# A change to a kernel

A Trainium2 kernel in raw Bass. Each change is traced through the code before it is run; then its result is given, and at the end why.

## The inputs

The reference program's inputs, by name, type and shape:

~~~text
x: float32 [8, 512, 512]
itok_B_0_15: int32 [8]
itok_B_34_63: int32 [8]
fside_Bx16xSxS_0: float32 [8, 16, 512, 512]
itok_B_0_7: int32 [8]
condB_dt: float32 [8]
mask_Bx1xSxS_bk0: bool [8, 1, 512, 512]
L0_cond_down_W: float32 [128, 512]
L0_cond_down_b: float32 [128]
L0_cond_up_W: float32 [512, 128]
L0_cond_up_b: float32 [512]
L0_cond_expert_W: float32 [16, 128, 128]
L0_cond_expert_b: float32 [16, 128]
L0_cond_domain_emb: float32 [16, 128]
L0_cond_ln_gamma: float32 [512]
L0_cond_ln_beta: float32 [512]
L1_cond_W_ada: float32 [512, 1024]
L1_cond_b_ada: float32 [1024]
L1_cond_Wq: float32 [512, 512]
L1_cond_bq: float32 [512]
L1_cond_Wk: float32 [512, 512]
L1_cond_bk: float32 [512]
L1_cond_Wv: float32 [512, 512]
L1_cond_bv: float32 [512]
L1_cond_Wo: float32 [512, 512]
L1_cond_bo: float32 [512]
L1_cond_W1: float32 [512, 2048]
L1_cond_b1: float32 [2048]
L1_cond_W2: float32 [2048, 512]
L1_cond_b2: float32 [512]
L1_cond_g2: float32 [512]
L1_cond_beta2: float32 [512]
L2_cond_Wi: float32 [8, 512, 2048]
L2_cond_bi: float32 [8, 2048]
L2_cond_Wo: float32 [8, 2048, 512]
L2_cond_bo: float32 [8, 512]
L2_cond_gamma: float32 [8, 512]
L2_cond_beta: float32 [8, 512]
L3_cond_A_grid: float32 [2, 512, 512]
L3_cond_B_grid: float32 [3, 512, 512]
~~~

## The kernel

This version passes the check below. Parts that the changes do not touch are left out, as marked.

~~~python
import math
from contextlib import ExitStack
import numpy as np
import concourse.bass as bass
from concourse import mybir
ALU = mybir.AluOpType
ACT = mybir.ActivationFunctionType
F32 = mybir.dt.float32
F16 = mybir.dt.float16
BF16 = mybir.dt.bfloat16
I32 = mybir.dt.int32
U8 = mybir.dt.uint8
LINKS_A = 18
LINKS_B = 134
P = 128
B, S, D = 8, 512, 512
T = S // P
C = D // P
NE0, A = 16, 128
H, HD = 16, 32
G = H // 4
FF = 2048
NF = FF // P
# ... lines 24 to 35 left out
        for key, bank in order:
# ... lines 37 to 55 left out
NR = 3
def pv_parts(u):
    return [(v, kb) for v in range(NQ // 2) for kb in range(T) if 2 * v + 3 + kb // 2 == u]
BESIDE = {0: [("v", 2), ("xT", 0), ("xT", 1)], 1: [("v", 3), ("xT", 2), ("xT", 3)],
          2: [("down",), ("q", 1)], 3: [("expert",), ("k", 1)], 4: [("up", 0), ("up", 1)],
          5: [("R", 0), ("up", 2), ("up", 3)], 6: [("q", 2)], 7: [("k", 2)], 9: [("R", 1)], 10: [("q", 3)],
          11: [("k", 3)], 13: [("R", 2)], 17: [("R", 3)]}
ACT_AFTER = {0: 3, 1: 3, 2: 3, 3: 2, 5: 0, 6: 3, 9: 0, 10: 3, 13: 0, 17: 0}
DVE_AFTER = {4: 2, 5: 2}
ACT_L0 = {8: (("scale0", 0), ("scale0", 1)), 9: (("scale0", 2), ("scale0", 3)),
          13: (("scale1", 0),), 14: (("scale1", 1),), 16: (("scale1", 2), ("scale1", 3))}
DVE_L0 = {5: (("stats0", 0), ("stats0", 1)), 6: (("stats0", 2), ("stats0", 3)),
          10: (("stats1", 0), ("stats1", 1)), 11: (("stats1", 2), ("stats1", 3))}
POOL_L0 = {2: (("up_bias",),), 9: (("rstd", 0),), 10: (("gain0", 0), ("gain0", 1)), 11: (("gain0", 2), ("gain0", 3)),
           14: (("rstd", 1),)}
OF_THIS = ("q", "k", "v", "R")
def attention_slots(final):
    order, ring = [], 0
    for u in range(SLOTS_ALL):
        if u < NQ:
            order += [(("S", u, i), i) for i in range(4)]
        for v, kb in pv_parts(u):
            if v % 2 == 0 and kb == 0:
                order.append((("ctx", v // 2), 7))
        keys = [("T", u - 2, 3)] if 1 < u <= NQ + 1 else []
        keys += [key for key in BESIDE.get(u, []) if not final or key[0] in OF_THIS] + ([("T", u - 1, i) for i in range(3)] if 0 < u <= NQ else [])
        for key in keys:
            order.append((key, 4 + ring % 3))
# ... lines 84 to 89 stand in the diff
    w2 = [(a["W2"][k * P:(k + 2) * P, :].rearrange("(k p) n -> p k n", p=P), k) for k in range(0, NF, 2)]
    return w1[:C] + w2[:2] + w1[C:C + 2] + w2[2:3] + w1[C + 2:] + w2[3:]
def staged(stage, late, i, at):
    v = stage[:, i, :] if i < C else late[:, i - C, :] if i < NS else stage[:, i - NS + 2, :]
    return v if isinstance(at, tuple) else v.rearrange("p (k n) -> p k n", k=2)
def staged_in(stage_in, i):
    if i < NS:
        return stage_in[i], 16
    return stage_in[(2, 3, NS, 0)[i - NS]], 32
def vectors(a, cols):
    return [(cols["g2"][:, :], a["g2"].partition_broadcast(P)), (cols["beta2"][:, :], a["beta2"].partition_broadcast(P)),
            (cols["b1"][:, :], a["b1"]), (cols["dt"][:, :], a["dt"].partition_broadcast(P)),
            (cols["b2"][:, :], a["b2"].partition_broadcast(P)), (cols["idx"][:, :], a["idx2"].rearrange("(o b) -> o b", o=1))]
def attention_order(final):
    order = [(("q", 0), 4), (("k", 0), 5), (("v", 0), 6), (("v", 1), 7)]
    order += attention_slots(final)
    order += [(("x1T", c), 4 + c) for c in range(C)]
    return order + [(("wo", t), t) for t in range(T)]
def is_final(it):
    return isinstance(it, int)
def attention_pass(nc, a, ada_rows, x2_dram, sh):
    stage, late, stage_in, cols, cols_in = sh["stage"], sh["late"], sh["stage_in"], sh["cols"], sh["cols_in"]
    x1T, x1T_split, w_hi, w_split, x2_out = sh["hT"], sh["hT_split"], sh["w_hi"], sh["w_split"], sh["x2_out"]
    banks = Banks(attention_order(False), ("ctx",))
    banks_final = Banks(attention_order(True), ("ctx",), attention_order(False))
    with ExitStack() as ctx:
        def sb(name, shape, dt):
            return ctx.enter_context(nc.sbuf_tensor(name, shape, dt))
        def sem(name):
            return ctx.enter_context(nc.semaphore(name))
# ... lines 120 to 140 left out
        xT = [sb(f"xT_{h}", [P, C, S], F16) for h in ("hi", "lo")]
        q32 = sh["w1_words"][:, 12:16, :]
        k32 = sb("k32", [P, C, S], F32)
        v32 = sb("v32", [P, T, D], F32)
        mask_raw = sb("mask_raw", [P, T, S], U8)
        mask_add = sb("mask_add", [P, T, S], BF16)
        NB = 6
        USES = [len(range(n, 2 * H, NB)) for n in range(NB)]
        bias = stage[:, :, :].rearrange("p n (h s) -> p n h s", h=2)
        tiles = sh["w1_words"][:, 0:4 * NR, :]
        nmax = sb("nmax", [P, 2, 4], F32)
        rsum = sb("rsum", [P, T, H], F32)
        rinv = sb("rinv", [P, T, 4], F32)
        rinv_x = sb("rinv_x", [P, T, P], F32)
        rinv_T = sb("rinv_T", [P, S], F32)
        ctx32 = sb("ctx32", [P, S], F32)
        pT = late[:, :, :].rearrange("p (v i) (t q) -> p v i t q", v=2, t=T)
        hid32 = rinv_T
        hT = [ctx32[:, h * D // 2:(h + 1) * D // 2].bitcast(F16) for h in range(2)]
        RAWS = [tiles[:, 8, :], tiles[:, 9, :]]
        RAWS += [tiles[:, 4 * i:4 * i + 4, :].rearrange("p t s -> p (t s)") for i in range(2)]
        RAWS += [pT[:, 0, 2 * i:2 * i + 2, :, :].rearrange("p i t q -> p (i t q)") for i in range(2)]
        x2t = tiles[:, 1:2 * T:2, :]
        steps_i = sb("steps_i", [P, B], I32)
        steps = sb("steps", [P, B], F32)
        freq = sb("freq", [P, 2], F32)
        ang = sb("ang", [P, C, B], F32)
        turns = sb("turns", [P, C, B], F32)
        emb = sb("emb", [P, C, B], F32)
        w_ada = bias[:, 0:4, :, :].rearrange("p n t s -> p n (t s)")
        b_ada = x1[0:1, 0:2, :].rearrange("p t d -> p (t d)")
        ones_row = sb("ones_row", [1, B], F32)
        rows = x1[0:B, 2:4, :].rearrange("p t d -> p (t d)")
        stats = sb("stats", [P, T, 6], F32)
        mv = sb("mv", [P, T, 2], F32)
        var = sb("var", [P, T], F32)
# ... lines 177 to 183 stand in the diff
        vec_later_in = sem("vec_later_in")
        dom_in = sem("dom_in")
        dom_clipped = sem("dom_clipped")
        ident_set = sem("ident_set")
        weights_split = sem("weights_split")
        x_in = sem("x_in")
        mask_in = sem("mask_in")
        expert_in = sem("expert_in")
        ada_in = sem("ada_in")
        bias_in = [sem(f"bias{i}_in") for i in range(NB)]
        mask_ready = sem("mask_ready")
        expert_ready = sem("expert_ready")
        x_hi = sem("x_hi")
        x1_hi = sem("x1_hi")
        stats_ready = sem("stats_ready")
        first_full = sem("first_tiles_full")
        weights_hi = sem("weights_hi")
        hid_ready = sem("hid_ready")
        steps_in = sem("steps_in")
        w_ada_in = sem("w_ada_in")
        angles_reduced = sem("angles_reduced")
        emb_ready = sem("emb_ready")
        ada_full = sem("ada_full")
        rows_ready = sem("ada_rows_ready")
        rows_out = sem("ada_rows_out")
        pool_chain = sem("pool_chain")
        pool_carrier = sem("pool_wait_carrier")
        xT_split = sem("xT_split")
# ... lines 212 to 238 left out
        block = ctx.enter_context(nc.Block())
        BEGUN = {"vector": (pT_ready[0], ctx_ready, scored, ctx_split),
                 "scalar": (x2_out, prob_ready, pT_ready[1], v32_ready), "tensor": (pv_done,)}
        base = {s: 1 for sems in BEGUN.values() for s in sems}
        base |= {xT_split: C, hid_ready: 2, y_ready: T, x1T_split: C, x2_ready: T}
        def begin(eng, name):
            for s in BEGUN[name]:
                eng.sem_inc(s, 1)
        def read_by(key):
            name, k = key[0], key[-1] if len(key) > 1 else 0
            return {"xT": (xT_split, C, k), "down": (hid_ready, 2, 0), "expert": (hid_ready, 2, 1),
                    "up": (y_ready, T, k), "x1T": (x1T_split, C, k), "q": (q32_ready, C, k),
                    "k": (k32_ready, C, k), "v": (v32_ready, T, k), "S": (scored, H * T, k),
                    "T": (pT_ready[k // 2], H * T // 2, k % 2), "R": (rinv_T_ready, G, k),
                    "ctx": (ctx_ready, G, k), "wo": (x2_ready, T, k)}[name]
        def place(it, key):
            return (banks_final if is_final(it) else banks).place[key]
        def claim(pe, it, key):
            bank, _, last = place(it, key)
            signal, per, k = read_by(last)
            if last[0] == "S":
# ... lines 260 to 262 left out
            first = (banks_final if is_final(it) else banks).first[key]
            pe.wait_ge(signal, base.get(signal, 0) + it * per + (0 if first else k + 1))
            return psum[bank]
        def arrived(eng, it, key):
            bank, before, _ = place(it, key)
            eng.wait_ge(full[bank], it * banks.uses[bank] + before + 1)
            return psum[bank]
        def full_of(it, key):
            return full[place(it, key)[0]]
        def beside(it, u):
            return [key for key in BESIDE.get(u, []) if not is_final(it) or key[0] in OF_THIS]
        FIRST = [("xT", c) for c in range(C)] + [("down",), ("expert",)] + [("up", t) for t in range(T)]
        FIRST += [("x1T", c) for c in range(C)]
        FIRST_BANK = {key: i if i < 6 else i - 6 for i, key in enumerate(FIRST)}
        def before_it(it):
            return 0 if it is None else it + 1
        def l0_tile(eng, it, key):
            if it is None:
                eng.wait_ge(first_full, FIRST.index(key) + 1)
                return psum[FIRST_BANK[key]]
# ... lines 283 to 293 left out
        def _(sp):
# ... lines 295 to 334 left out
            for dst, src in vectors(a, cols):
                sp.dma_start(dst, src).then_inc(cols_in, 16)
            def sequence(it):
# ... lines 338 to 344 left out
                if is_final(it):
                    sp.wait_ge(x2_out, 1 + 64)
                else:
                    nxt = (it + 1) % B
                    sp.wait_ge(x1_hi, it * C + C)
                    sp.sem_inc(sp_carrier, 1)
                    load_expert(bass.ds(nxt, 1))
                for t in range(T):
                    sp.wait_ge(x1b_ready, it * T + t + 1)
                    sp.sem_inc(sp_carrier, 1)
                    if is_final(it):
# ... lines 356 to 358 left out
                if not is_final(it):
# ... lines 360 to 370 left out
            for i in range(C):
                sp.dma_start(staged(stage, late, i, pieces[i][1]), pieces[i][0]).then_inc(stage_in[i], 16)
            sp.wait_ge(x2_out, 1 + 64)
            sp.dma_start(stage[:, C:C + 2, :].rearrange("p n (h s) -> p (n h) s", h=2),
                         x2_dram[0].rearrange("(t p) d -> p t d", p=P)).then_inc(stage_in[NS], 16)
            sp.wait_ge(pv_done, 1 + B * (NQ // 2))
            for i in range(C, NS):
                sp.dma_start(staged(stage, late, i, pieces[i][1]), pieces[i][0]).then_inc(stage_in[i], 16)
        @block.gpsimd
        def _(pool):
# ... lines 381 to 393 left out
            def rstd_of_norm(base, q, which):
                def link(ins):
                    pool_link(base, ins)
                    pool.sem_inc(pool_carrier, 1)
                pool.wait_ge(stats_ready, q * (2 * T) + (which + 1) * T)
                pool.sem_inc(pool_carrier, 1)
# ... lines 400 to 410 left out
            def gain(it, base, which, t):
                q = before_it(it)
                times, plus = ((ln_g[:, :], ln_b[:, :]), (ada[:, 0, :], ada[:, 1, :]))[which]
                if is_final(it):
                    times, plus = cols["g2"][:, :], cols["beta2"][:, :]
# ... lines 416 to 422 left out
            def sequence(it):
# ... lines 424 to 431 left out
                for u in range(NQ):
                    n = 2 * u
                    pool.wait_ge(bias_in[n % NB], (it * USES[n % NB] + n // NB + 1) * 16)
                    pool.tensor_tensor(bias[:, n % NB, :, :], bias[:, n % NB, :, :],
                                       mask_add[:, u % T, :].unsqueeze(1).to_broadcast([P, 2, S]), ALU.add).then_inc(masked, 1)
                    for part in POOL_L0.get(u, ()):
                        if part[0] == "up_bias" and not is_final(it):
                            up_bias(it)
                        if part[0] == "rstd" and not (is_final(it) and part[1]):
# ... lines 441 to 443 left out
                if is_final(it):
# ... lines 445 to 450 left out
            pool.wait_ge(cols_in, 16 * len(cols))
            sequence(B - 1)
        @block.tensor
        def _(pe):
            begin(pe, "tensor")
            pe.wait_ge(ident_set, 3)
            def three(out, w, x, first, last):
                pe.matmul(out, w[0], x[0], start=first, stop=False)
                pe.matmul(out, w[0], x[1], start=False, stop=False)
                return pe.matmul(out, w[1], x[0], start=False, stop=last)
            def transposes(bank, c):
                for t in range(T):
                    mm = pe.transpose(bank[:, t * P:(t + 1) * P], xin[:, t, c * P:(c + 1) * P], ident[:, :])
                return mm
            def l0_products(it, key):
                q = before_it(it)
                name, i = key[0], key[-1]
                bank = psum[FIRST_BANK[key]] if it is None else claim(pe, it, key)
                if name == "xT":
                    pe.wait_ge(x_in, q * 64 + 64)
                    mm = transposes(bank, i)
                if name == "x1T":
                    pe.wait_ge(ln0_ready if is_final(it) else x1_ready, q * T + T)
                    mm = transposes(bank, i)
                if name == "down":
                    pe.wait_ge(xT_split, q * C + C)
                    for c in range(C):
                        mm = three(bank[:, :], [w[:, c, :] for w in wdown], [x[:, c, :] for x in xT], c == 0, c == C - 1)
                if name == "expert":
                    pe.wait_ge(expert_ready, q + 1)
                    pe.wait_ge(g_split, q + 1)
                    mm = three(bank[:, :], [w[:, :] for w in wexp], hT, True, True)
                if name == "up":
                    pe.wait_ge(e_split, q + 1)
                    mm = three(bank[:, :], [x[:, i * P:(i + 1) * P] for x in hT], [w[:, :] for w in wup], True, True)
                mm.then_inc(first_full if it is None else full_of(it, key), 1)
            def spin(bank, n):
                for _ in range(n):
                    pe.matmul(psum[bank][:, 0:P], ident_bf[:, :], ident_bf[:, :], start=True, stop=True)
            SPINS = {("xT", 0): 64, ("down",): 38, ("expert",): 50, ("up", 0): 26}
# ... lines 491 to 497 left out
            for i in range(2):
                for c in range(C):
                    pe.matmul(psum[6 + i][0:B, :], emb[:, c, :], w_ada[:, c, i * D:(i + 1) * D], start=(c == 0), stop=False)
                pe.wait_ge(ident_set, 4)
                pe.matmul(psum[6 + i][0:B, :], ones_row[:, :], b_ada[:, i * D:(i + 1) * D], start=False, stop=True)\
# ... lines 503 to 506 left out
            for t in range(T):
# ... lines 508 to 510 left out
                for c in range(C):
                    mm = pe.transpose(psum[FIRST_BANK[("x1T", c)]][:, t * P:(t + 1) * P], xin[:, t, c * P:(c + 1) * P],
                                      ident[:, :])
                    if t == T - 1:
                        mm.then_inc(first_full, 1)
            spin(0, 38)
            pe.wait_ge(weights_split, 3)
            def sequence(it):
                def project(key):
# ... lines 520 to 523 left out
                    if key == ("q", 0):
                        for c in range(C):
                            pe.wait_ge(x1_hi, it * C + c + 1)
                            for w in wq:
                                pe.matmul(bank[:, :], w[:, c, 0:P], x1T[0][:, c, :], start=c == 0 and w is wq[0], stop=False)
                        for c in range(C):
                            pe.wait_ge(x1T_split, it * C + c + 1)
                            mm = pe.matmul(bank[:, :], wq[0][:, c, 0:P], x1T[1][:, c, :], start=False, stop=c == C - 1)
                        mm.then_inc(full_of(it, key), 1)
                        return
                    for c in range(C):
                        if name == "v":
                            w, x = [p[:, c, m * P:(m + 1) * P] for p in x1T], [p[:, c, :] for p in wv]
                        else:
                            w = [p[:, c, m * P:(m + 1) * P] for p in (wq if name == "q" else wk)]
                            x = [p[:, c, :] for p in x1T]
                        mm = three(bank[:, :], w, x, c == 0, c == C - 1)
                    mm.then_inc(full_of(it, key), 1)
                def spread(g):
                    bank = claim(pe, it, ("R", g))
                    pe.wait_ge(rinv_ready, it * G + g + 1)
                    for t in range(T):
                        mm = pe.transpose(bank[:, t * P:(t + 1) * P], rinv_x[:, t, :], ident[:, :])
                    mm.then_inc(full_of(it, ("R", g)), 1)
                def scores(u):
# ... lines 549 to 554 left out
                    for i in range(4):
                        bank = claim(pe, it, ("S", u, i))
                        if i >= 2:
                            pe.matmul(bank[:, :], ident_bf[:, :], mask_add[:, j, :], start=True, stop=False)
                    for i in range(4):
                        rows = slice(HD * i, HD * i + HD)
                        pe.matmul(psum[i][:, :], q32[rows, g, j * P:(j + 1) * P], k32[rows, g, :],
                                  start=i < 2, stop=True).then_inc(full[i], 1)
                def values(v, kb):
                    g = v // 2
                    if kb == 0:
                        if v % 2 == 0:
                            claim(pe, it, ("ctx", g))
# ... lines 568 to 570 left out
                    cols = slice((v % 2) * 2 * P, (v % 2) * 2 * P + 2 * P)
                    for i in range(4):
                        h = 4 * g + i
                        mm = pe.matmul(psum[7][HD * i:HD * i + HD, cols], v32[:, kb, h * HD:(h + 1) * HD],
                                       pT[:, v % 2, i, kb, :], start=kb == 0, stop=kb == T - 1)
                    if kb == T - 1:
                        mm.then_inc(pv_done, 1)
                def turn(u, i):
                    pe.wait_ge(prob_ready, 1 + it * HT + 4 * u + i + 1)
                    bank = claim(pe, it, ("T", u, i))
                    for t in range(T):
                        mm = pe.transpose(bank[:, t * P:(t + 1) * P], tiles[:, 4 * (u % NR) + i, t * P:(t + 1) * P],
                                          ident[:, :])
                    mm.then_inc(full_of(it, ("T", u, i)), 1)
                def out_products(c):
# ... lines 586 to 588 left out
                    for t in range(T):
                        if c == 0:
                            claim(pe, it, ("wo", t))
                        mm = three(psum[t][:, :], [x[:, c, t * P:(t + 1) * P] for x in xT],
                                   [p[:, c, :] for p in wo], c == 0, c == C - 1)
                        if c == C - 1:
                            mm.then_inc(full_of(it, ("wo", t)), 1)
                for key in (("q", 0), ("k", 0), ("v", 0), ("v", 1)):
                    project(key)
                for u in range(SLOTS_ALL):
                    if u < NQ:
                        scores(u)
                    if 1 < u <= NQ + 1:
                        turn(u - 2, 3)
                    for key in beside(it, u):
                        if key[0] in ("q", "k", "v"):
                            project(key)
                        elif key[0] == "R":
                            spread(key[1])
                        else:
                            l0_products(it, key)
                    if 0 < u <= NQ:
                        turn(u - 1, 0)
                        turn(u - 1, 1)
                    if u == NQ + 1:
                        out_products(0)
                        out_products(1)
                    for v, kb in pv_parts(u):
                        values(v, kb)
                    if 0 < u <= NQ:
                        turn(u - 1, 2)
                for c in range(C):
# ... lines 621 to 626 stand in the diff
        @block.scalar
        def _(act):
            begin(act, "scalar")
            def l0_part(it, key):
                q = before_it(it)
                if key[0] == "xT":
                    bank = l0_tile(act, it, key)
                    act.activation(xT[0][:, key[1], :], bank[:, :], ACT.Copy).then_inc(x_hi, 1)
                if key[0] == "x1T":
                    bank = l0_tile(act, it, key)
                    act.activation(x1T[0][:, key[1], :], bank[:, :], ACT.Copy).then_inc(x1_hi, 1)
                if key[0] == "down":
                    bank = l0_tile(act, it, key)
                    act.activation(hid32[:, :], bank[:, :], ACT.Gelu, scale=1.0 / WS, bias=down_b[:, :])\
                        .then_inc(hid_ready, 1)
                if key[0] == "expert":
                    act.wait_ge(expert_ready, q + 1)
                    act.wait_ge(g_split, q + 1)
                    bank = l0_tile(act, it, key)
                    act.activation(hid32[:, :], bank[:, :], ACT.Identity, scale=1.0 / WS, bias=exp_bias[:, :])\
                        .then_inc(hid_ready, 1)
                if key[0] in ("scale0", "scale1"):
                    which, t = int(key[0] == "scale1"), key[1]
                    act.wait_ge(rstd_ready, q * 2 + which + 1)
                    act.activation(xin[:, t, :], xin[:, t, :], ACT.Identity, scale=rstd[:, t:t + 1],
                                   bias=shift[:, t:t + 1]).then_inc(scaled1 if which else scaled0, 1)
            def weight_hi(i):
# ... lines 654 to 672 left out
            for i, plus in ((0, 1.0), (1, 0.0)):
                act.wait_ge(ada_full, i + 1)
                act.activation(rows[:, i * D:(i + 1) * D], psum[6 + i][0:B, :], ACT.Identity, bias=plus).then_inc(rows_ready, 1)
            weight_hi(5)
            for c in range(C):
                l0_part(None, ("x1T", c))
            def sequence(it):
                def take(key):
# ... lines 681 to 688 left out
                    elif name == "R":
                        bank = arrived(act, it, key)
                        act.wait_ge(ctx_ready, 1 + it * G + m)
                        if not is_final(it):
# ... lines 693 to 707 left out
                for u in range(SLOTS_ALL):
# ... lines 709 to 722 left out
                    for part in ACT_L0.get(u, ()):
                        if part[0] == "scale0" or not is_final(it):
# ... lines 725 to 728 left out
                for c in range(2):
                    l0_part(it, ("x1T", c))
                context_hi(G - 1)
                for c in range(2, C):
                    l0_part(it, ("x1T", c))
                if is_final(it):
                    for i in range(C):
                        act.wait_ge(stage_in[i], 16)
                        act.activation(sh["w1"][0][:, i, 0:2 * D], stage[:, i, :], ACT.Copy, scale=WS).then_inc(w_hi, 1)
                for t in range(T):
                    act.wait_ge(x2_ready, T + it * T + t + 1)
                    act.dma_start(x2_dram[it, t * P:(t + 1) * P, :], x2t[:, t, :]).then_inc(x2_out, 16)
# ... lines 741 to 744 left out
        def _(dve):
# ... lines 746 to 753 left out
            dve.sem_inc(x2_ready, T)
# ... lines 755 to 783 left out
            def l0_part(link, it, part):
# ... lines 785 to 797 left out
                if name == "xT":
                    bank = psum[FIRST_BANK[part] if it is None else place(it, part)[0]]
                    dve.wait_ge(x_hi, q * C + i + 1)
                    dve.tensor_tensor(xT[1][:, i, :], bank[:, :], xT[0][:, i, :], ALU.subtract).then_inc(xT_split, 1)
                if name in ("g", "e"):
                    dve.wait_ge(hid_ready, q * 2 + (1 if name == "g" else 2))
                    link(dve.tensor_copy(hT[0], hid32[:, :]))
                    dve.tensor_tensor(hT[1], hid32[:, :], hT[0], ALU.subtract)\
                        .then_inc(g_split if name == "g" else e_split, 1)
                if name == "y":
                    bank = l0_tile(dve, it, ("up", i))
# ... lines 809 to 811 left out
                if name in ("stats0", "stats1"):
                    if is_final(it):
# ... lines 814 to 817 left out
                    dve.sem_inc(carrier, 1)
                    dve.bn_aggr(mv[:, i, :], stats[:, i, :]).then_inc(stats_ready, 1)
                if name == "x1T":
                    bank = psum[FIRST_BANK[part] if it is None else place(it, part)[0]]
                    dve.wait_ge(x1_hi, q * C + i + 1)
                    dve.tensor_tensor(x1T[1][:, i, :], bank[:, :], x1T[0][:, i, :], ALU.subtract).then_inc(x1T_split, 1)
# ... lines 824 to 834 left out
            def stats_first(ready):
# ... lines 836 to 840 left out
                dve.sem_inc(carrier, 1)
                for t in range(T):
                    dve.bn_aggr(mv[:, t, :], stats[:, t, :]).then_inc(stats_ready, 1)
            def rstd_first(which):
                dve.wait_ge(stats_ready, which * T + T)
                dve.sem_inc(carrier, 1)
                link(dve.tensor_scalar(var[:, :], mv[:, :, 1], 1e-5, None, ALU.add))
                rsqrt_steps(dve, link, var[:, :], rstd[:, :], newt[:, :], rstd[:, :].bitcast(I32), var[:, :].bitcast(I32))
                dve.sem_inc(rstd_ready, 1)
            def norm_first(which, tiles):
                times, plus = ((ln_g[:, :], ln_b[:, :]), (ada[:, 0, :], ada[:, 1, :]))[which]
                for t in tiles:
# ... lines 853 to 855 left out
                    dve.sem_inc((scaled0, scaled1)[which], 1)
# ... lines 857 to 872 left out
            for c in range(C):
                l0_part(link, None, ("x1T", c))
# ... lines 875 to 877 left out
            def sequence(it):
# ... lines 879 to 882 left out
                def take(key):
# ... lines 884 to 888 left out
                    part = {"xT": ("xT", m), "down": ("g",), "expert": ("e",), "up": ("y", m)}.get(name)
                    if part:
                        l0_part(link, it, part)
                def context(g):
# ... lines 893 to 895 left out
                    dve.tensor_tensor(ctx32[:, :], psum[7][:, :], rinv_T[:, :], ALU.mult).then_inc(ctx_ready, 1)
# ... lines 897 to 903 left out
                if not is_final(it):
                    l0_part(link, it, ("expert_weights",))
                for u in range(SLOTS_ALL):
                    if u == 0:
                        dve.wait_ge(x2_out, 1 + it * 64)
                    for i in range(5):
# ... lines 910 to 913 left out
                        if i < 4 and u < NQ:
                            half = n // 2
                            bank = arrived(dve, it, ("S", u, i))
# ... lines 917 to 920 left out
                            dve.sem_inc(carrier, 1)
# ... lines 922 to 943 left out
                    for part in DVE_L0.get(u, ()):
                        if part[0] == "stats0" or not is_final(it):
                            l0_part(link, it, part)
                for c in range(2):
                    l0_part(link, it, ("x1T", c))
                context_lo(G - 1)
                for c in range(2, C):
                    l0_part(link, it, ("x1T", c))
                if is_final(it):
                    for i in range(C):
                        dve.wait_ge(w_hi, i + 1)
                        dve.scalar_tensor_tensor(out=sh["w1"][1][:, i, 0:2 * D], in0=stage[:, i, :], scalar=WS,
                                                 in1=sh["w1"][0][:, i, 0:2 * D], op0=ALU.mult, op1=ALU.subtract).then_inc(w_split, 1)
# ... lines 957 to 974 left out
def ffn_pass(nc, a, x2_dram, out, sh):
    stage, late, stage_in, cols, cols_in = sh["stage"], sh["late"], sh["stage_in"], sh["cols"], sh["cols_in"]
    w1, xT, w_hi, w_split = sh["w1"], sh["hT"], sh["w_hi"], sh["w_split"]
# ... lines 978 to 982 left out
    for n in range(STEPS):
# ... lines 984 to 987 left out
        in_ring(("up", n))
# ... lines 989 to 993 left out
    with ExitStack() as ctx:
        def sb(name, shape, dt):
            return ctx.enter_context(nc.sbuf_tensor(name, shape, dt))
        def sem(name):
            return ctx.enter_context(nc.semaphore(name))
        w2 = [sb(f"w2_{h}", [P, NF, D], F16) for h in ("hi", "lo")]
        wl = [sb(f"wl_{h}", [P, NW, 2 * D], F16) for h in ("hi", "lo")]
        raw = stage[:, 0:2, :]
        prod = stage[:, 2:4, :].rearrange("p n (h d) -> p (n h) d", h=2)
        tmp, outt = (stage[:, i, :].rearrange("p (h d) -> p h d", h=2) for i in (4, 5))
        x2_first = stage[:, C:C + 2, :].rearrange("p n (h d) -> p (n h) d", h=2)
        ident = sb("ident2", [P, P], F32)
        dmat = sb("dmat", [P, 10, P], F16)
        bi = sb("bi", [P, NF], F32)
        g2, beta2, b2, b1, dt, idx = (cols[n] for n in ("g2", "beta2", "b2", "b1", "dt", "idx"))
        l2_rows = sb("l2_rows", [P, 3, D], F32)
        x2n, x2 = (late[:, i:i + 2, :].rearrange("p n (h d) -> p (n h) d", h=2) for i in (0, 2))
        h2 = sb("h2", [P, T, D], F32)
        f = sb("f", [P, T, D], F32)
        g32 = sb("g32", [P, 2, S], F32)
        gT = [sb(f"g2T_{h}", [P, 4, S], F16) for h in ("hi", "lo")]
        grid = sb("grid", [P, 3, D], F32)
        halo_w = sb("halo_w", [8, P], F16)
        halo = sb("halo", [8, T, D], F16)
        vsp, msp = ([late[:, i + j, :].bitcast(F16).rearrange("p (t d) -> p t d", t=T) for j in range(2)] for i in (4, 6))
        edge = sb("edge", [P, 4], F32)
        last_grid = [w.rearrange("p c f -> p (c f)").bitcast(F32).rearrange("p (h t d) -> p h t d", h=2, t=T)[:, half, :, :]
                     for w in (w1[0][:, :, :], w1[1][:, :, :]) for half in range(2)] + [prod[:, :, :]]
        last_prod = [w[:, :, :].rearrange("p k d -> p (k d)").bitcast(F32) for w in w2]
        last_ghost = sb("last_ghost", [P, 6], F32)
        half_id, minus_half_id, minus_id = (x2[:, 0, i * P:(i + 1) * P] for i in range(3))
        stats = sb("stats2", [P, T, 6], F32)
        mv = sb("mv2", [P, T, 2], F32)
# ... lines 1027 to 1033 stand in the diff
        halo_in = sem("halo_in")
        ident_set = sem("ffn_ident_set")
        zeroed = sem("zeroed")
        x2_in = sem("x2_in")
        rows_in = sem("rows_in")
        chunk_in = [sem(f"chunk{i}_in") for i in range(2)]
        chunk_hi = sem("chunk_hi")
        chunk_split = sem("chunk_split")
        alpha_in = sem("alpha_grids_in")
        beta_in = sem("beta_grids_in")
        hi_done = sem("ffn_hi_done")
        h2T_split = sem("h2T_split")
        x3T_split = sem("x3T_split")
        gelu_ready = sem("gelu_ready")
        g_split = sem("ffn_g_split")
        down_done = sem("down_done")
        acc_full = sem("acc_full")
        x3_ready = sem("x3_ready")
        x3b_ready = sem("x3b_ready")
        r_ready = sem("r_ready")
        x2b_ready = sem("x2b_ready")
        h2_ready = sem("h2_ready")
        f_ready = sem("f_ready")
        alpha_prod = sem("alpha_prod")
        v_ready = sem("v_ready")
        grid_hi = sem("grid_hi")
        alpha_done = sem("alpha_done")
        beta_prod = sem("beta_prod")
# ... lines 1062 to 1077 left out
        block = ctx.enter_context(nc.Block())
# ... lines 1079 to 1081 left out
        def begin(eng, name):
            for s in BEGUN[name]:
                eng.sem_inc(s, 1)
        def is_first(it):
            return isinstance(it, int) and it == 0
        def claim(pe, it, key):
            bank, _, last = banks.place[key]
            k = last[1]
            signal, per = {"h2T": (h2T_split, C), "x3T": (x3T_split, C), "up": (gelu_ready, STEPS),
                           "L3": (sum_ready, T)}[last[0]]
            if last[0] == "L3":
                if not is_first(it) and not banks.first[key]:
                    pe.wait_ge(signal, base[signal] + (it - 1) * per + k + 1)
                elif not is_first(it):
                    pe.wait_ge(signal, base[signal] + (it - 1) * per)
            elif not is_first(it) or not banks.first[key] or signal in base:
                pe.wait_ge(signal, base.get(signal, 0) + it * per + (0 if banks.first[key] else k + 1))
            return psum[bank]
        def arrived(eng, it, key):
            bank, before, _ = banks.place[key]
            eng.wait_ge(full[bank], it * banks.uses[bank] + before + 1)
            return psum[bank]
        def full_of(key):
            return full[banks.place[key][0]]
# ... lines 1106 to 1108 left out
        for i, (src, at) in enumerate(weight_pieces(a)):
            if isinstance(at, tuple):
                width = slice(at[1] * 1024, (at[1] + 1) * 1024)
                PIECES.append((src, staged(stage, late, i, at), w1[0][:, at[0], width], w1[1][:, at[0], width]))
            else:
                PIECE_OF_ROW[at] = i
                PIECES.append((src, staged(stage, late, i, at), w2[0][:, at:at + 2, :], w2[1][:, at:at + 2, :]))
        HALF_OF_W1 = 1 + max(i for i, (_, at) in enumerate(weight_pieces(a)) if isinstance(at, tuple))
# ... lines 1117 to 1133 left out
        def _(sp):
            for i in range(NS, len(PIECES)):
                if i < NS + 2:
                    sp.wait_ge(w_split, i - NS + 3)
                else:
                    sp.wait_ge(x2b_ready, T)
                signal, _ = staged_in(stage_in, i)
# ... lines 1141 to 1144 left out
            def sequence(it):
                e = sp.value_load(idx[0:1, 0:1] if is_first(it) else idx[0:1, bass.ds(it, 1)], min_val=0, max_val=NE2 - 1)
# ... lines 1147 to 1149 left out
                def load_rows():
                    if not is_first(it):
# ... lines 1152 to 1154 left out
                def load_next_x2():
                    sp.wait_ge(x2b_ready, it * T + T)
                    if is_first(it):
                        sp.wait_ge(w_split, C + 2)
# ... lines 1159 to 1168 left out
                if not is_first(it):
# ... lines 1170 to 1202 left out
        def _(pool):
# ... lines 1204 to 1209 left out
            pool.wait_ge(cols_in, 16 * len(cols))
            pool.wait_ge(stage_in[NS], 16)
            pool.wait_ge(w_split, 2 * C)
            for t in range(T):
                move_x2(pool, x2_first, t)
            def sequence(it):
                if not is_first(it):
# ... lines 1217 to 1233 left out
        def stencil(pe, bank, t, rows_beside, begins=True):
            terms = []
            for m, parts in ((0, vsp), (5, msp)):
                diag = m + (0 if t == 0 else 2 if t == T - 1 else 1)
                for blk, tt in ((diag, t), (m + 3, t - 1), (m + 4, t + 1)):
                    if 0 <= tt < T and not (rows_beside and tt != t):
                        terms += [(dmat[:, blk, :], part[:, tt, :]) for part in parts]
            if rows_beside:
                terms.append((halo_w[:, :], halo[:, t, :]))
            for i, (w, x) in enumerate(terms):
                mm = pe.matmul(bank[:, :], w, x, start=begins and i == 0, stop=(i == len(terms) - 1))
            return mm
        def last_views(t):
            v = last_prod[t % 2]
            ext = [v[:, i * (D + 2):(i + 1) * (D + 2)] for i in range(3)]
            plain = [v[:, 3 * (D + 2) + i * D:3 * (D + 2) + (i + 1) * D] for i in range(2)]
            return ext, plain
        @block.tensor
        def _(pe):
            def three(out, w, x, first, last):
                pe.matmul(out, w[0], x[0], start=first, stop=False)
                pe.matmul(out, w[0], x[1], start=False, stop=False)
                return pe.matmul(out, w[1], x[0], start=False, stop=last)
            def h2_transposes(bank, c):
                for t in range(T):
                    mm = pe.transpose(bank[:, t * P:(t + 1) * P], h2[:, t, c * P:(c + 1) * P], ident[:, :])
                return mm
# ... lines 1261 to 1270 stand in the diff
                        if n % NF == 0:
                            if n:
                                pe.wait_ge(x3T_split, it * C + c + 1)
                            elif not is_first(it):
                                pe.wait_ge(h2T_split, it * C)
                        w = [x[:, c, k * P:(k + 1) * P] for x in w1] if n < NF else \
                            [x[:, k % NW, c * P:(c + 1) * P] for x in wl]
                        mm = three(bank[:, :], w, [x[:, c, :] for x in xT], c == 0, c == C - 1)
                    mm.then_inc(full_of(("up", n)), 1)
                def down(n):
                    k = n % NF
                    if is_first(it) and n in PIECE_OF_ROW:
                        pe.wait_ge(w_split, PIECE_OF_ROW[n] + 1)
                    pe.wait_ge(g_split, 1 + it * STEPS + n + 1)
                    w = [x[:, k, :] for x in w2] if n < NF else [x[:, k % NW, D:2 * D] for x in wl]
                    for t in range(T):
                        if n == 0 and t == 0:
                            pe.wait_ge(r_ready, 1 + it * T)
                        mm = three(psum[t][:, :], [x[:, n % 4, t * P:(t + 1) * P] for x in gT], w, k == 0, k == NF - 1)
                        if k == NF - 1:
                            mm.then_inc(acc_full, 1)
                    if k < NF - 1:
                        mm.then_inc(down_done, 1)
                def run_stencil(t):
                    bank = claim(pe, it, ("L3", t))
                    if is_first(it):
                        pe.sem_inc(full_of(("L3", t)), 1)
# ... lines 1298 to 1302 left out
                    stencil(pe, bank, t, True).then_inc(full_of(("L3", t)), 1)
                for half in range(2):
                    if half:
                        if is_first(it):
                            pe.wait_ge(ident_set, 2)
                        run_stencil(0)
                        for t in range(T):
                            pe.wait_ge(x3_ready, it * T + T)
                            for c in range(C):
                                mm = pe.transpose(psum[c][:, t * P:(t + 1) * P], x2[:, t, c * P:(c + 1) * P], ident[:, :])
                                if t == T - 1:
                                    mm.then_inc(full_of(("x3T", c)), 1)
                        run_stencil(1)
                    for n in range(half * NF, half * NF + NF):
                        up(n)
# ... lines 1318 to 1321 left out
                    if half:
                        pe.wait_ge(h2_ready, it * T + T)
                        for c in range(C):
                            h2_transposes(claim(pe, it, ("h2T", c)), c).then_inc(full_of(("h2T", c)), 1)
# ... lines 1326 to 1330 left out
            def last_stencil(t):
                pe.wait_ge(last_split, min(T, t + 2))
                stencil(pe, psum[t], t, False, False).then_inc(full[t], 1)
            pe.wait_ge(r_ready, 1 + B * T)
            pe.wait_ge(last_id_ready, 3)
            for t in range(T):
# ... lines 1337 to 1340 left out
                for i, (w, x) in enumerate(terms):
                    mm = pe.matmul(psum[t][:, :], w, x, start=i == 0, stop=False)
                mm.then_inc(last_beta_read, 1)
# ... lines 1344 to 1358 left out
        def _(act):
            begin(act, "scalar")
            def piece_hi(i):
                _, src, hi, _ = PIECES[i]
                act.wait_ge(*staged_in(stage_in, i))
                act.activation(hi, src, ACT.Copy, scale=WS).then_inc(w_hi, 1)
            act.wait_ge(cols_in, 16 * len(cols))
            def sequence(it):
# ... lines 1367 to 1370 left out
                for n in range(STEPS):
# ... lines 1372 to 1375 left out
                    bank = arrived(act, it, ("up", n))
# ... lines 1377 to 1380 left out
                    if is_first(it):
                        if n == 1:
                            act.wait_ge(sh["x2_out"], 1 + B * 64)
# ... lines 1384 to 1392 left out
                    if n in ALPHA and not is_first(it):
                        alpha_hi(act, prev, ALPHA.index(n))
                    if n in SUM and not is_first(it):
# ... lines 1396 to 1412 left out
        def _(dve):
# ... lines 1414 to 1422 left out
            def norm_stats(link, src, tiles):
# ... lines 1424 to 1426 left out
                dve.sem_inc(carrier, 1)
# ... lines 1428 to 1497 left out
            dve.wait_ge(cols_in, 16 * len(cols))
            dve.tensor_scalar(idx[:, :], idx[:, :], 0, NE2 - 1, ALU.max, ALU.min).then_inc(idx_clipped, 1)
            def piece_lo(i):
                _, src, hi, lo = PIECES[i]
                dve.wait_ge(w_hi, i + 1)
                dve.scalar_tensor_tensor(out=lo, in0=src, scalar=WS, in1=hi, op0=ALU.mult, op1=ALU.subtract).then_inc(w_split, 1)
            def sequence(it, link):
                prev = it - 1
                def lo_of(key, k, c, signal):
                    dve.wait_ge(hi_done, it * 2 * C + k + 1)
                    dve.tensor_tensor(xT[1][:, c, :], psum[banks.place[key][0]][:, :], xT[0][:, c, :], ALU.subtract)\
                        .then_inc(signal, 1)
                for n in range(STEPS):
                    if n == NF:
                        for t in range(T):
                            dve.wait_ge(acc_full, it * 2 * T + t + 1)
                            dve.wait_ge(x2b_ready, it * T + t + 1)
                            dve.scalar_tensor_tensor(out=x2[:, t, :], in0=psum[t][:, :], scalar=1.0 / WS,
# ... lines 1516 to 1518 left out
                    if n in SUM and not is_first(it):
# ... lines 1520 to 1526 left out
                    if is_first(it):
# ... lines 1528 to 1535 left out
                    if not is_first(it):
# ... lines 1537 to 1551 left out
                for t in range(T):
                    dve.wait_ge(acc_full, it * 2 * T + T + t + 1)
                    dve.wait_ge(x3b_ready, it * T + t + 1)
                    dve.scalar_tensor_tensor(out=f[:, t, :], in0=psum[t][:, :], scalar=1.0 / WS, in1=x2[:, t, :],
# ... lines 1556 to 1596 left out
                mark(dve.tensor_tensor(m0, last_grid[0][:, t, :], x, ALU.mult))
                w = tmp[:, 0, :]
                link(dve.tensor_tensor(w, m1[:, 2:D + 2], m1[:, 0:D], ALU.subtract))
                dve.scalar_tensor_tensor(out=w, in0=w, scalar=0.5, in1=m0, op0=ALU.mult, op1=ALU.subtract)\
                    .then_inc(last_w_ready, 1)
                dve.wait_ge(last_m2_hi, t + 1)
                dve.tensor_tensor(msp[1][:, t, :], m2, msp[0][:, t, :], ALU.subtract)
                dve.wait_ge(last_w_hi, t + 1)
                dve.tensor_tensor(vsp[1][:, t, :], w, vsp[0][:, t, :], ALU.subtract).then_inc(last_split, 1)
            for t in range(T + 2):
                if t < T:
                    last_products(t)
                if t >= 2:
                    dve.wait_ge(full[t - 2], B + 1)
                    dve.wait_ge(out_ready, 1 + (B - 1) * T + t - 2)
                    dve.scalar_tensor_tensor(out=tmp[:, 1, :], in0=psum[t - 2][:, :], scalar=dt[:, B - 1:B],
                                             in1=f[:, t - 2, :], op0=ALU.mult, op1=ALU.add).then_inc(step_ready, 1)
def four_layers(nc, a, out):
    ada_rows = nc.dram_tensor("ada_rows", (B, 2 * D), F32).ap()
    x2 = nc.dram_tensor("x2_rows", (B, S, D), F32).ap()
    with ExitStack() as ctx:
        stage = ctx.enter_context(nc.sbuf_tensor("stage", [P, 6, 2 * D], F32))
        late = ctx.enter_context(nc.sbuf_tensor("late", [P, 8, 2 * D], F32))
        shapes = [(n, [P, D], F32) for n in ("g2", "beta2", "b2")] + [("b1", [P, NF], F32), ("dt", [P, B], F32), ("idx", [1, B], I32)]
        cols = {n: ctx.enter_context(nc.sbuf_tensor(n, shape, dtype)) for n, shape, dtype in shapes}
        stage_in = [ctx.enter_context(nc.semaphore(f"stage{i}_in")) for i in range(NS + 1)]
        w1_words = ctx.enter_context(nc.sbuf_tensor("w1_words", [P, 16, D], F32))
# ... lines 1624 to 1631 stand in the diff
def stencil_blocks():
    d1, d2 = np.zeros((S, S)), np.zeros((S, S))
    for i in range(1, S - 1):
        d1[i, i - 1:i + 2] = -0.5, 0, 0.5
        d2[i, i - 1:i + 2] = 0.5, -1, 0.5
    d1[0, :3] = -1.5, 2, -0.5
    d1[-1, -3:] = 0.5, -2, 1.5
    d2[0, :4] = 1, -2.5, 2, -0.5
    d2[-1, -4:] = -0.5, 2, -2.5, 1
    cut = [m[i * P:(i + 1) * P, j * P:(j + 1) * P].T
           for m in (d1, d2) for i, j in ((0, 0), (1, 1), (T - 1, T - 1), (1, 0), (1, 2))]
    return np.stack(cut, 1).astype(np.float16)
def halo_weights():
    w = np.zeros((8, P), np.float16)
    w[:, 0][:4] = -0.5, -0.5, 0.5, 0.5
    w[4:, P - 1] = 0.5
    return w
def laid_out(inputs):
    w = {n: np.ascontiguousarray(np.asarray(v)) for n, v in inputs.items()}
    col = lambda v: v.reshape(-1, P).T
    half = D // 2
    a = {
        "x": w["x"], "dom": w["itok_B_0_15"], "steps": w["itok_B_34_63"], "idx2": w["itok_B_0_7"],
        "dt": w["condB_dt"], "bias": w["fside_Bx16xSxS_0"], "mask": w["mask_Bx1xSxS_bk0"][:, 0],
        "freqs": col(np.exp(np.arange(half, dtype=np.float32) * np.float32(-math.log(10000.0) / (half - 1)))),
        "dmat": stencil_blocks(), "halo": halo_weights(),
        "exp_WT": w["L0_cond_expert_W"].transpose(0, 2, 1),
        "exp_vec": np.stack([w["L0_cond_expert_b"], w["L0_cond_domain_emb"]], -1),
# ... lines 1660 to 1675 left out
def kernel(**inputs):
# ... lines 1677 to 1682 left out
    out = nc.dram_tensor("out", (B, S, D), F32, kind="ExternalOutput").ap()
    four_layers(nc, a, out)
    return run_bass_kernel_spmd(nc, [arrays], core_ids=[0]).results[0]["out"]
~~~

## The check

Each version is built for the chip and then run in the instruction-level simulator with its race detector on. The run must end, and the outputs must be finite and agree with the reference within bounds. A version can fail by a data race, a semaphore race, a deadlock, NaN or inf, wrong values, a read of memory that it has not written, or a refusal by the build. The simulator fills memory that was never written with NaN and refuses most reads of bytes that still belong to an earlier tile. The race detector takes semaphore waits and drains, with what follows from them, as order. Queue order serves between TensorE's matmuls and transposes, except in the row-tile case below; on another engine it does not order a compute instruction's write after an earlier compute instruction's read, whatever the distance. It also counts as data races, when nothing orders them, two engines on one PSUM bank and 32-partition quadrant, reads included; two matmuls from different row tiles of one tiling mode into one bank and quadrant; and two Pool instructions in which different Q7 cores both read or both write the same 16 partitions, the cores being counted from each operand's start partition. A wait on an engine's compute instruction covers its earlier compute instructions. Most reads of SBUF or PSUM bytes last written under another tensor's name are refused, padding included.

## Change 1, to the kernel above

~~~diff
--- before.py
+++ after.py
@@ -84,6 +84,7 @@
             ring += 1
     return order
 NS = 12
+AHEAD = 4
 PIECE_AT = {0: (4, 5), **{n: (n + 5,) for n in range(1, 11)}}
 def weight_pieces(a):
     w1 = [(a["W1"][c * P:(c + 1) * P, half * 1024:(half + 1) * 1024], (c, half)) for half in range(2) for c in range(C)]
@@ -177,7 +178,7 @@
         rstd = sb("rstd", [P, T], F32)
         shift = sb("shift", [P, T], F32)
         newt = sb("newt", [P, T], F32)
-        psum = [ctx.enter_context(nc.psum_tensor(f"bank{i}", [P, S], F32)) for i in range(8)]
+        psum = sh["psum"]
         full = [sem(f"bank{i}_full") for i in range(8)]
         raw_in = [sem(f"raw{i}_in") for i in range(6)]
         vec_in = sem("vec_in")
@@ -621,6 +622,15 @@
                     l0_products(it, ("x1T", c))
                 out_products(2)
                 out_products(3)
+                if is_final(it):
+                    for n in range(AHEAD):
+                        for c in range(C):
+                            if n == 0:
+                                pe.wait_ge(x1T_split, (it + 2) * C)
+                                pe.wait_ge(w_split, c + 1)
+                            mm = three(psum[4 + n][:, :], [w[:, c, n * P:(n + 1) * P] for w in sh["w1"]],
+                                       [x[:, c, :] for x in x1T], c == 0, c == C - 1)
+                        mm.then_inc(sh["ups_ahead"], 1)
             with pe.Fori(0, B - 1) as it:
                 sequence(it)
             sequence(B - 1)
@@ -1027,7 +1037,7 @@
         var = sb("var2", [P, T], F32)
         rstd = sb("rstd2", [P, T], F32)
         newt = sb("newt2", [P, T], F32)
-        psum = [ctx.enter_context(nc.psum_tensor(f"ffn_bank{i}", [P, S], F32)) for i in range(8)]
+        psum = sh["psum"]
         full = [sem(f"ffn_bank{i}_full") for i in range(8)]
         idx_clipped = sem("idx_clipped")
         dmat_in = sem("dmat_in")
@@ -1261,10 +1271,14 @@
             pe.wait_ge(sh["hT_split"], (B + 1) * C)
             def sequence(it):
                 def up(n):
+                    if is_first(it) and n < AHEAD:
+                        pe.wait_ge(sh["ups_ahead"], n + 1)
+                        pe.sem_inc(full_of(("up", n)), 1)
+                        return
                     bank = claim(pe, it, ("up", n))
                     k = n % NF
-                    if is_first(it) and n in (0, NF // 2):
-                        pe.wait_ge(w_split, C if n == 0 else HALF_OF_W1)
+                    if is_first(it) and n == NF // 2:
+                        pe.wait_ge(w_split, HALF_OF_W1)
                     if n >= NF:
                         pe.wait_ge(chunk_split, 1 + it * NF + k + 1)
                     for c in range(C):
@@ -1624,8 +1638,9 @@
         w1 = [w1_words[:, 8 * i:8 * i + 8, :].rearrange("p n d -> p (n d)").bitcast(F16).rearrange("p (c f) -> p c f", c=C)
               for i in range(2)]
         hT = [ctx.enter_context(nc.sbuf_tensor(f"hT_{h}", [P, C, S], F16)) for h in ("hi", "lo")]
-        sh = {"stage": stage, "late": late, "cols": cols, "w1_words": w1_words, "w1": w1, "hT": hT, "stage_in": stage_in}
-        for n in ("cols_in", "hT_split", "w_hi", "w_split", "x2_out"):
+        psum = [ctx.enter_context(nc.psum_tensor(f"bank{i}", [P, S], F32)) for i in range(8)]
+        sh = {"psum": psum, "stage": stage, "late": late, "cols": cols, "w1_words": w1_words, "w1": w1, "hT": hT, "stage_in": stage_in}
+        for n in ("cols_in", "hT_split", "w_hi", "w_split", "x2_out", "ups_ahead"):
             sh[n] = ctx.enter_context(nc.semaphore(n))
         attention_pass(nc, a, ada_rows, x2, sh)
         ffn_pass(nc, a, x2, out, sh)
~~~

### Trace

1. Hunks in order.
 - `AHEAD = 4`: a module constant.
 - Attention `psum = sh["psum"]`: eight banks, `[P, S]` F32, no longer allocated in this pass.
 - Attention PE tail, final iteration only: four groups into `psum[4 + n]`, reading `sh["w1"]` and `x1T`, with waits on `x1T_split` and `w_split` and increments of `ups_ahead`.
 - FFN `psum = sh["psum"]`: replaces the `ffn_bank{i}` tensors.
 - FFN `up(n)`: n = 0..3 of the first iteration become a wait, a `sem_inc` and a return. The `w_split >= C` wait at n = 0 goes.
 - `four_layers`: allocates `bank0..7` and `ups_ahead`, and adds both to `sh`.

2. Allocation. Eight tensors of 512 F32 are 2 KiB per partition each, which is all of PSUM. Both passes formerly allocated eight in turn; now there is one set for both. Nothing is allocated twice, since both old list comprehensions are replaced. The FFN reads results under the name `bank4..7` through the same handles that the attention PE wrote. The rule on bytes last written under another name is met. SBUF does not grow, and one semaphore is added.

3. Does the added block read a complete, correct weight piece? `w1_words` has 16 rows of 512 F32. `w1[0]` takes rows 0..7 and `w1[1]` rows 8..15, each seen as F16 `[P, 4, 2048]`. The final ACT loop writes `sh["w1"][0][:, i, 0:2 * D]`, columns 0..1023 of chunk i, in word row 2i. DVE writes the low part in word row 8 + 2i after `dve.wait_ge(w_hi, i + 1)`, then increments `w_split`. The new reads are columns n*128 to n*128+127: 0..127 at n = 0, 384..511 at n = 3, all inside 0..1023. At n = 0 the PE waits for `w_split` 1, 2, 3, 4 as c goes 0..3, each before reading chunk c. DVE's low part follows ACT's high part through `w_hi`, so one wait covers both. For n = 1..3 all four chunks are already awaited.

4. Can those weight rows be overwritten while the PE reads them? `x2t = tiles[:, 1:2 * T:2, :]` is word rows 1, 3, 5, 7. The new reads use rows 0, 2, 4, 6 and 8, 10, 12, 14, so writing `x2t` is disjoint. In the FFN, half-1 pieces go to columns 1024..2047, the odd rows. `last_grid` overlays the weights only for the last stencil, when later PE increments cover these matmuls. No overlap in time is shown.

5. The activation operand. `x1T` is `sh["hT"]`, and `x1T_split` is `sh["hT_split"]`. The prologue's `l0_part(None, ("x1T", c))` gives C = 4 increments, and each of B = 8 iterations gives 4 more. After it = 0 the total is 8, after it = 3 it is 20, after it = 7 it is 36. The new wait is `(it + 2) * C` with it = 7, which is 36, equal to the FFN's `(B + 1) * C`. Too low or unreachable? Neither: 36 is exactly the total, all from DVE. DVE waits on `x1_hi` before each subtract, so the high halves are covered too. The F16 stationary `[128, 128]` and moving `[128, 512]` operands are legal, with 512 output columns in one bank.

6. Are banks 4..7 free when the new groups start? `attention_order` puts `("x1T", c)` in bank 4 + c, so these are the last tenants; `wo` sits in banks 0..3. ACT reads bank 4 + c for the high part, and DVE reads it after `x1_hi`, then increments `x1T_split`. The wait for 36 precedes every write to banks 4..7, so both readers have finished. Older tenants (`T`, `R`, projections, and `ctx` in bank 7) had to be released before the x1T claims. ACT and DVE work on `wo` touches banks 0..3 only, so no bank is shared across engines.

7. Accumulation. The Trainium skill's PSUM page says `first_mm` clears the written bits of the bank and quadrants written, and that later matmuls without it add. Each group starts at c == 0 with `start=True`, runs 4 × 3 = 12 matmuls, and has its bank to itself. The same products, in the same order, are what the old `up(n)` issued: `w1[:, c, k*P:(k+1)*P]` against `xT[:, c, :]` with k = n. The values are unchanged.

8. Could the PE's new waits close a cycle? DVE's final order is x1T 0 and 1, `context_lo(G - 1)`, x1T 2 and 3, then the w1 low parts. It needs x1T transposes, already issued by the PE, and ACT's `w_hi`. ACT needs `stage_in[i]`, loaded by SP. The PE has already issued `out_products(2)` and `(3)`, so every `wo` bank completes without the added block. No engine needs `ups_ahead` except the PE itself, after its own increments. SP's omitted waits came before this change and can only depend on PE work placed ahead of the added block. No cycle.

9. The hand-over. `ups_ahead` becomes 1, 2, 3, 4 as the groups finish, attached to the last matmul of each. In the FFN, `pe.wait_ge(sh["ups_ahead"], n + 1)` precedes `pe.sem_inc(full_of(("up", n)), 1)`. The PSUM page warns that a sequencer increment alone is no completion signal. Here the preceding wait is on an engine-attached increment, so that warning is answered. ACT's `arrived` then reads a finished bank.

10. Counts on the FFN `full` semaphores. Each of the first four ups formerly added one by its matmul; now `sem_inc` adds one. `banks.uses` and `before` stay right for it = 0, a middle iteration and the last. Can a different increment meet the wait for up 0? The next `up` in the same bank passes through `claim`, which waits on `gelu_ready` for the prior tenant, so it comes after ACT's use.

11. Is `banks.place[("up", n)]` equal to 4 + n? The ring definition, lines 978 to 993, is left out in part. `down` accumulates in `psum[t]`, 0..3, across many ups, so an up cannot live there; four other banks remain. `in_ring(("up", n))` is called in n order. Starting the ring at 4 fits, but the line is unseen. No printed line contradicts it.

12. Removed waits. The skipped `claim` for n = 0..3 issued no wait in the first iteration; the attention readers of banks 4..7 are closed off by step 6 at 36. The removed `w_split >= C` matters for up 4..7, reading columns 512..1023: the PE itself waited for `w_split` 4 earlier on the same queue. At n = 8, `HALF_OF_W1` is still awaited. The `hT_split` wait before `sequence` remains. Next overwrites of `hT` come from x3T transposes, issued later by the PE, whose completion covers the early reads.

13. Banks 0..3 in the FFN: `down(0)` waits on `g_split` and `r_ready` as before, so their reuse after `wo` is untouched. No matmul sits between the added block and the first `up` that could write banks 4..7.

14. Weighing. The riskiest access is the write of `psum[4 + n]` over x1T tiles that ACT and DVE read; `pe.wait_ge(x1T_split, (it + 2) * C)` = 36 closes it. The second is weight readiness, closed by `pe.wait_ge(w_split, c + 1)`. The bank mapping rests on a partly unseen ring, consistent with everything printed. The forecast is that the version passes.

Verdict before the run: it passes the check (chance of passing: 88 in 100).

### Result

The version passed the check. It also gave the right result on a Trainium2 chip.

## Why change 1 passed

A near version read memory that it had not written, or went out of bounds:

~~~text
RuntimeError: Attempt to read data for psum tensor ffn_bank4 (id: 13) accessed memory that's potentially conflicting with
  - bank4 (line 181, 
~~~

From that version to this one:

~~~diff
--- before.py
+++ after.py
@@ -179,5 +179,5 @@
         shift = sb("shift", [P, T], F32)
         newt = sb("newt", [P, T], F32)
-        psum = [ctx.enter_context(nc.psum_tensor(f"bank{i}", [P, S], F32)) for i in range(8)]
+        psum = sh["psum"]
         full = [sem(f"bank{i}_full") for i in range(8)]
         raw_in = [sem(f"raw{i}_in") for i in range(6)]
@@ -1038,5 +1038,5 @@
         rstd = sb("rstd2", [P, T], F32)
         newt = sb("newt2", [P, T], F32)
-        psum = [ctx.enter_context(nc.psum_tensor(f"ffn_bank{i}", [P, S], F32)) for i in range(8)]
+        psum = sh["psum"]
         full = [sem(f"ffn_bank{i}_full") for i in range(8)]
         idx_clipped = sem("idx_clipped")
@@ -1639,5 +1639,6 @@
               for i in range(2)]
         hT = [ctx.enter_context(nc.sbuf_tensor(f"hT_{h}", [P, C, S], F16)) for h in ("hi", "lo")]
-        sh = {"stage": stage, "late": late, "cols": cols, "w1_words": w1_words, "w1": w1, "hT": hT, "stage_in": stage_in}
+        psum = [ctx.enter_context(nc.psum_tensor(f"bank{i}", [P, S], F32)) for i in range(8)]
+        sh = {"psum": psum, "stage": stage, "late": late, "cols": cols, "w1_words": w1_words, "w1": w1, "hT": hT, "stage_in": stage_in}
         for n in ("cols_in", "hT_split", "w_hi", "w_split", "x2_out", "ups_ahead"):
             sh[n] = ctx.enter_context(nc.semaphore(n))
~~~

The change moves the first four `up` products of the FFN into the attention pass: its PE writes `psum[4 + n]`, and the FFN's engines read those banks. The easiest break is the tensor's name. With a set named `bank{i}` in one pass and `ffn_bank{i}` in the other, the same PSUM bytes are written under one name and read under another. The near version did this, and its message says so: a read of `ffn_bank4` conflicts with `bank4`. Its diff differs only in where the PSUM tensors are made. The passing version allocates `bank{i}` once in `four_layers`, and both passes take `psum = sh["psum"]`. The rule, that most reads of bytes last written under another tensor's name are refused, comes from the stated check and from the message.

The other risks close in printed code. `pe.wait_ge(x1T_split, (it + 2) * C)` is 36 at `it` = 7: 4 from the prologue and 32 from eight iterations. It puts ACT's and DVE's reads of the `x1T` tiles before the bank writes. `pe.wait_ge(w_split, c + 1)` covers each weight chunk. `ups_ahead` is raised by each group's last matmul and awaited before `pe.sem_inc(full_of(("up", n)), 1)`.

The trace in hindsight. The forecast was right. Step 2 decided it: one set of handles serves both passes, which is what the near version lacked. Step 10 has one phrase that is too general: "The next `up` in the same bank passes through `claim`, which waits on `gelu_ready`" holds only where the bank's last tenant is an `up`. After `h2T` it waits on `h2T_split`; after `L3` it waits on `sum_ready`, and in the first iteration not at all. Step 11 rested on left-out lines for the ring start; the pass settles that doubt, since another bank for these ups would give wrong data. Step 8 rested partly on SP lines left out, and the run ended without deadlock.

To carry over. When a matmul result is produced in one pass and consumed in a later one, check that both passes use the same PSUM tensor handle, and that the early write waits for the last readers of that bank.
